# A change to a kernel

A Trainium2 kernel in Tile for eight cores. Each change is traced through the code before it is run; then its result is given, and at the end why.

## The inputs

From the reference program:

~~~python
kernel_name = 'mk_conv_attn_hybrid_d2_conv_nchw256_r2_8e67aa'
~~~

The reference program's inputs, by name, type and shape, before any split over the cores:

~~~text
x: bfloat16 [2, 128, 32, 32]
L0_conv_gn_weight: bfloat16 [128]
L0_conv_gn_bias: bfloat16 [128]
L0_conv_qkv_weight: bfloat16 [384, 128]
L0_conv_out_weight: bfloat16 [128, 128]
L0_conv_out_bias: bfloat16 [128]
L1_attn_Wk: bfloat16 [128, 128]
L1_attn_bk: bfloat16 [128]
L1_attn_Wq: bfloat16 [128, 128]
L1_attn_bq: bfloat16 [128]
L1_attn_Wv: bfloat16 [128, 128]
L1_attn_bv: bfloat16 [128]
L1_attn_Wr: bfloat16 [128, 128]
L1_attn_br: bfloat16 [128]
L1_ffn_Wr: bfloat16 [128, 8]
L1_ffn_br: bfloat16 [8]
L1_ffn_ln_g: bfloat16 [8, 128]
L1_ffn_ln_b: bfloat16 [8, 128]
L1_ffn_W1: bfloat16 [8, 128, 512]
L1_ffn_b1: bfloat16 [8, 512]
L1_ffn_W2: bfloat16 [8, 512, 128]
L1_ffn_b2: bfloat16 [8, 128]
~~~

## The kernel

This version passes the check below. Parts that the changes do not touch are left out, as marked.

~~~python
import math
import ml_dtypes
import numpy as np
import concourse.bass as bass
from concourse import mybir
AF = mybir.ActivationFunctionType
ALU = mybir.AluOpType
AX = mybir.AxisListType
BF = mybir.dt.bfloat16
F32 = mybir.dt.float32
I32 = mybir.dt.int32
RG = [list(range(8))]
EPS = 1e-5
# ... lines 14 to 16 left out
def kernel(tc, ins, outs):
    nc = tc.nc
    out = outs[0]
    PE, ACT, DVE, POOL, SP = (mybir.EngineType.PE, mybir.EngineType.Activation, mybir.EngineType.DVE,
# ... lines 21 to 25 left out
    cb = np.concatenate([eye, np.ones((128, 128), np.float32), one0, hmask], axis=1)
# ... lines 27 to 29 left out
    cfm = np.concatenate([gmask, hm4, np.full((128, 2), -0.5, np.float32), np.full((128, 1), EPS, np.float32),
                          np.full((128, 9), math.e, np.float32)], axis=1)
# ... lines 32 to 36 left out
    with (
        tc.sbuf_pool(name="const", bufs=1) as cp,
        tc.sbuf_pool(name="work", bufs=2) as wp,
        tc.psum_pool(name="psT", bufs=4) as psT,
        tc.psum_pool(name="psM", bufs=4) as psM,
    ):
        def mm_tile(shape, dt=F32):
            return psM.tile(shape, dt, name="mm", tag="mm")
        def bank(shape):
            return psT.tile(shape, F32, name="t", tag="t")
        def nosync(a, b):
            tc.add_manual_dep(a.ins, b.ins.name,
                              mybir.DependencyInfo(mybir.DependencyClass.NoSync, mybir.DependencyReason.DATA),
                              reason="engine order")
        x_sb = [cp.tile([128, 1024], BF, name=f"x{b}") for b in range(2)]
        xv = ins["x"][:].rearrange("b c h w -> b c (h w)")
        nc.sync.dma_start(out=x_sb[0][:], in_=xv[0])
        cbf = cp.tile([128, 512], BF, name="cbf_sb")
        nc.scalar.dma_start(out=cbf[:, 0:128], in_=cbf_d[:, 0:128])
        qkvw = cp.tile([128, 3, 128], BF, name="qkvw")
        nc.scalar.dma_start(out=qkvw[:], in_=ins["L0_conv_qkv_weight"][:].rearrange("(t p) c -> p t c", p=128))
        nc.scalar.preload_act_table_set("natural_log_exp_and_others")
        ident, onesb, one0b = cbf[:, 0:128], cbf[:, 128:256], cbf[:, 256:384]
        hmask3 = cbf[:, 384:512].rearrange("p (h v) -> p h v", h=8)
        rows = cp.tile([32, 128], BF, name="rows")
        nc.gpsimd.memset(rows[:], 0.0)
        row0 = cp.tile([128, 2, 128], BF, name="row0")
        nc.gpsimd.memset(row0[:], 0.0)
        cf = cp.tile([128, 144], F32, name="cf_sb")
        nc.sync.dma_start(out=cf[:], in_=cf_d[:])
        gmaskf, hm4f, mhalf, epst, etile = cf[:, 0:128], cf[:, 128:132], cf[:, 132:134], cf[:, 134:135], cf[:, 135:143]
        for i, n in enumerate(["L0_conv_gn_weight", "L0_conv_gn_bias"]):
            nc.sync.dma_start(out=rows[i : i + 1, :], in_=ins[n][:].unsqueeze(0))
        nc.sync.dma_start(out=x_sb[1][:], in_=xv[1])
        nc.sync.dma_start(out=cbf[:, 128:512], in_=cbf_d[:, 128:512])
        pid = nc.gpsimd.partition_id()
        rows2 = cp.tile([32, 128], BF, name="rows2")
        nc.gpsimd.memset(rows2[:], 0.0)
        wsm = cp.tile([128, 5, 128], BF, name="wsm")
        for i, n in enumerate(["L0_conv_out_weight", "L1_attn_Wk", "L1_attn_Wq", "L1_attn_Wv", "L1_attn_Wr"]):
            nc.sync.dma_start(out=wsm[:, i, :], in_=ins[n][:])
        nc.sync.dma_start(out=rows2[8:16, :], in_=ins["L1_ffn_ln_g"][:])
        nc.sync.dma_start(out=rows2[16:24, :], in_=ins["L1_ffn_ln_b"][:])
        w1_sb = cp.tile([128, 8, 512], BF, name="w1_sb")
        w2_sb = cp.tile([128, 8, 512], BF, name="w2_sb")
        for hf in range(2):
            nc.sync.dma_start(out=w1_sb[:, 4 * hf : 4 * hf + 4, :],
                              in_=ins["L1_ffn_W1"][4 * hf : 4 * hf + 4].rearrange("e d h -> d e h"))
        for hf in range(2):
            nc.sync.dma_start(out=w2_sb[:, 4 * hf : 4 * hf + 4, :].rearrange("p e (hc d) -> p e hc d", hc=4),
                              in_=ins["L1_ffn_W2"][4 * hf : 4 * hf + 4].rearrange("e (p hc) d -> p e hc d", hc=4))
        xo = cp.tile([128, 2, 128], BF, name="xo")
        def own(b):
            nc.gpsimd.tensor_copy(
                out=xo[:, b, :].unsqueeze(2),
                in_=x_sb[b][:].rearrange("p (d j) -> p d j", j=8)[:, :, bass.ds(pid, 1)])
        own(0)
        nc.gpsimd.dma_start(out=row0[0:1, 0, :], in_=ins["L0_conv_out_bias"][:].unsqueeze(0))
        own(1)
        nc.gpsimd.dma_start(out=row0[0:1, 1, :], in_=ins["L1_attn_bq"][:].unsqueeze(0))
        for i, n in enumerate(["L1_attn_br", "L1_attn_bv"]):
            nc.gpsimd.dma_start(out=rows2[i : i + 1, :], in_=ins[n][:].unsqueeze(0))
        esl = cp.tile([128, 2, 128], BF, name="esl")
        nc.gpsimd.dma_start(out=esl[:].rearrange("p e t -> p (e t)"), in_=esel_d[:])
        b1_sb = cp.tile([128, 512], BF, name="b1_sb")
        for g in range(4):
            nc.gpsimd.dma_start(out=b1_sb[32 * g : 32 * g + 8, :], in_=ins["L1_ffn_b1"][:])
        wr_sb = cp.tile([128, 8], BF, name="wr_sb")
        nc.gpsimd.dma_start(out=wr_sb[:], in_=ins["L1_ffn_Wr"][:])
        fbr = cp.tile([128, 8], BF, name="fbr")
        nc.gpsimd.dma_start(out=fbr[:], in_=ins["L1_ffn_br"][:].unsqueeze(0).broadcast_to([128, 8]))
        b2_sb = cp.tile([8, 128], BF, name="b2_sb")
        nc.gpsimd.dma_start(out=b2_sb[:], in_=ins["L1_ffn_b2"][:])
        ez = [cp.tile([128, 4, 2, 48], BF, name=f"ez{b}") for b in range(2)]
        va = [cp.tile([128, 8, 17], BF, name=f"va{b}") for b in range(2)]
        for b in range(2):
            nc.gpsimd.memset(ez[b][:], 0.0)
            nc.gpsimd.memset(va[b][:, :, 16:17], 1.0)
        identf = cp.tile([128, 128], F32, name="identf")
        nc.gpsimd.tensor_copy(out=identf[:], in_=ident)
# ... lines 117 to 183 stand in the diff
                    kt = 4 * i + t
# ... lines 185 to 207 stand in the diff
                                 start=(kt == 0 and h == 0), stop=(kt == 7 and h == 3))
        def normalise(po, on):
# ... lines 210 to 241 stand in the diff
            nc.vector.memset(mpad[:], 0.0)
            mh = wp.tile([128, 4, 2], F32, name="mh", bufs=1)
            for h in range(4):
                for i in range(2):
                    s = bank([128, 512])
                    nc.tensor.matmul(s[:], lhsT=q[32 * h : 32 * h + 32, :], rhs=k[32 * h : 32 * h + 32, 512 * i : 512 * i + 512],
                                     start=True, stop=True)
                    nc.vector.tensor_reduce(out=mh[:, h, i : i + 1], in_=s[:], axis=AX.X, op=ALU.max, negate=True)
            nc.vector.tensor_tensor(out=mpad[:, :, 0:1], in0=mh[:, :, 0:1], in1=mh[:, :, 1:2], op=ALU.min)
            pm = mm_tile([128, 128], BF)
            nc.tensor.transpose(pm[:], mpad[:].rearrange("p h i -> p (h i)"), ident)
            mT = wp.tile([128, 128], BF, name="mT", bufs=1)
            nc.vector.tensor_copy(out=mT[:], in_=pm[:])
            pt_sb = wp.tile([128, 8, 4, 128], BF, name="pT2", bufs=1)
            for h in range(4):
                for i in range(2):
                    t = bank([128, 4, 128])
                    nc.tensor.matmul(t[:], lhsT=onesb[32 * h : 32 * h + 1, :],
                                     rhs=mT[32 * h : 32 * h + 1, :].unsqueeze(1).broadcast_to([1, 4, 128]),
                                     start=True, stop=False)
                    for j in range(4):
                        kt = 4 * i + j
                        nc.tensor.matmul(t[:, j, :], lhsT=k[32 * h : 32 * h + 32, 128 * kt : 128 * kt + 128],
                                         rhs=q[32 * h : 32 * h + 32, :], start=False, stop=(j == 3))
                    nc.scalar.activation(out=pt_sb[:, 4 * i : 4 * i + 4, h, :], in_=t[:], func=AF.Exp)
            po = mm_tile([128, 4, 33])
            for h in range(4):
                pv_mm(po, pt_sb, v, h, range(8))
            normalise(po, on)
        def rstd(b, dst, var, act):
            if act:
                nc.scalar.activation(out=dst, in_=var, func=AF.Ln, bias=epst)
                nc.scalar.activation(out=dst, in_=dst, func=AF.Exp, scale=-0.5)
# ... lines 275 to 309 stand in the diff
            nc.vector.tensor_scalar(out=dg[:], in0=ident, scalar1=nm[:, 0:1], scalar2=None, op0=ALU.mult)
            nc.tensor.matmul(pkq[:, 0, :], lhsT=onesb, rhs=dg[:], start=False, stop=True)
# ... lines 312 to 317 stand in the diff
            pc = mm_tile([128, 17])
            for s in range(2):
                for qd in range(4):
# ... lines 321 to 327 stand in the diff
                (recv,) = cc.sems
# ... lines 329 to 360 stand in the diff
            nc.vector.tensor_reduce(out=cs[:].unsqueeze(2), in_=cw[:].rearrange("p s v -> p v s"), axis=AX.X, op=ALU.add)
            rz = wp.tile([128, 1], F32, name="rz")
            nc.vector.reciprocal(rz[:], cs[:, 16:17])
# ... lines 364 to 373 stand in the diff
            nc.vector.tensor_add(out=t2[:], in0=po2[:], in1=t1[:])
            st = wp.tile([128, 6], F32, name="st2")
            nc.vector.bn_stats(st[:], t2[:])
            mv = wp.tile([128, 2], F32, name="mv2")
            nc.vector.bn_aggr(mv[:], st[:])
            ve = wp.tile([128, 2], F32, name="ve2")
            nc.vector.tensor_scalar(out=ve[:, 0:1], in0=mv[:, 1:2], scalar1=1.0 + EPS, scalar2=EPS * EPS, op0=ALU.mult, op1=ALU.add)
            nc.vector.tensor_scalar(out=ve[:, 1:2], in0=mv[:, 1:2], scalar1=1.0, scalar2=EPS, op0=ALU.mult, op1=ALU.add)
# ... lines 382 to 406 stand in the diff
            nc.vector.tensor_add(out=L[:], in0=pl[:], in1=fbr[:])
            top = wp.tile([128, 8], F32, name="top")
            nc.vector.max(top[:], L[:])
            nb = wp.tile([128, 1], F32, name="nb")
            nc.vector.tensor_scalar(out=nb[:], in0=top[:, 0:1], scalar1=top[:, 1:2], scalar2=-0.5, op0=ALU.add, op1=ALU.mult)
# ... lines 412 to 470 stand in the diff
            with tc.collective(replica_groups=RG, shared_outs=[allx[:]], sems=1) as cc:
# ... lines 472 to 533 stand in the diff
~~~

## The check

Each version is built for the chip and then run in the instruction-level simulator with its race detector on. The run must end, and the outputs must be finite and agree with the reference within bounds. A version can fail by a data race, a semaphore race, a deadlock, NaN or inf, wrong values, a read of memory that it has not written, or a refusal by the build. The simulator fills memory that was never written with NaN and refuses most reads of bytes that still belong to an earlier tile. Tile gives a tile its slot at its first write; tiles of one tag take their slots in the order in which the code first writes them, while other ready work may be reordered; a deadlock over slots is found when the kernel is built. The race detector takes semaphore waits and drains, with what follows from them, as order. Queue order serves between TensorE's matmuls and transposes, except in the row-tile case below; on another engine it does not order a compute instruction's write after an earlier compute instruction's read, whatever the distance. It also counts as data races, when nothing orders them, two engines on one PSUM bank and 32-partition quadrant, reads included; two matmuls from different row tiles of one tiling mode into one bank and quadrant; and two Pool instructions in which different Q7 cores both read or both write the same 16 partitions, the cores being counted from each operand's start partition. A wait on an engine's compute instruction covers its earlier compute instructions. Most reads of SBUF or PSUM bytes last written under another tensor's name are refused, padding included.

## Change 1, to the kernel above

~~~diff
--- before.py
+++ after.py
@@ -117,67 +117,79 @@
         wrf = cp.tile([128, 8], F32, name="wrf")
         nc.gpsimd.tensor_copy(out=wrf[:], in_=wr_sb[:])
         wqkvT = cp.tile([128, 3, 128], BF, name="wqkvT")
-        pt = mm_tile([128, 3, 128], BF)
-        for t in range(3):
-            nc.tensor.transpose(pt[:, t, :], qkvw[:, t, :], ident)
-        nc.scalar.activation(
-            out=wqkvT[:].rearrange("c t (n i) -> c n t i", n=4),
-            in_=pt[:].rearrange("c t p -> c (t p)").rearrange("c (n t i) -> c n t i", n=4, t=3),
-            func=AF.Copy)
         cols = cp.tile([128, 32], F32, name="cols")
-        pt = mm_tile([128, 32], BF)
-        nc.tensor.transpose(pt[:], rows[:], ident[0:32, 0:32])
-        nc.vector.tensor_copy(out=cols[:], in_=pt[:])
         gbb = cp.tile([128, 1], BF, name="gbb")
-        nc.vector.tensor_copy(out=gbb[:], in_=cols[:, 1:2])
-        pt = mm_tile([128, 2])
-        nc.tensor.matmul(pt[:, 0:1], lhsT=wqkvT[:, 0, :], rhs=gbb[:], start=True, stop=True)
-        nc.tensor.matmul(pt[:, 1:2], lhsT=wqkvT[:, 2, :], rhs=gbb[:], start=True, stop=True)
         beta = cp.tile([128, 2], F32, name="beta")
-        nc.vector.tensor_copy(out=beta[:], in_=pt[:])
+        def s_w1():
+            pt = mm_tile([128, 3, 128], BF)
+            for t in range(3):
+                nc.tensor.transpose(pt[:, t, :], qkvw[:, t, :], ident)
+            nc.scalar.activation(
+                out=wqkvT[:].rearrange("c t (n i) -> c n t i", n=4),
+                in_=pt[:].rearrange("c t p -> c (t p)").rearrange("c (n t i) -> c n t i", n=4, t=3),
+                func=AF.Copy)
+            yield
+            pt = mm_tile([128, 32], BF)
+            nc.tensor.transpose(pt[:], rows[:], ident[0:32, 0:32])
+            nc.vector.tensor_copy(out=cols[:], in_=pt[:])
+            nc.vector.tensor_copy(out=gbb[:], in_=cols[:, 1:2])
+            yield
+            pt = mm_tile([128, 2])
+            nc.tensor.matmul(pt[:, 0:1], lhsT=wqkvT[:, 0, :], rhs=gbb[:], start=True, stop=True)
+            nc.tensor.matmul(pt[:, 1:2], lhsT=wqkvT[:, 2, :], rhs=gbb[:], start=True, stop=True)
+            nc.vector.tensor_copy(out=beta[:], in_=pt[:])
+            yield
         INV = 1.0 / math.sqrt(128.0)
-        K, V, Q, FLAG = [None] * 2, [None] * 2, [None] * 2, [None] * 2
-        def gn(b):
+        K, V, Q, XN, FLAG, ON, T1, PKQ, ALLP, QT, R2 = ([None, None] for _ in range(11))
+        PT = [cp.tile([128, 8, 4, 128], BF, name=f"pT{b}") for b in range(2)]
+        def s_gn(b):
             st = wp.tile([128, 2, 6], F32, name="gst")
-            for i in range(2):
-                nc.vector.bn_stats(st[:, i, :], x_sb[b][:, 512 * i : 512 * i + 512])
             mv = wp.tile([128, 2], F32, name="gmv")
+            nc.vector.bn_stats(st[:, 0, :], x_sb[b][:, 0:512])
+            if b == 1:
+                yield
+            nc.vector.bn_stats(st[:, 1, :], x_sb[b][:, 512:1024])
             nc.vector.bn_aggr(mv[:], st[:])
             nc.vector.scalar_tensor_tensor(out=mv[:, 1:2], in0=mv[:, 0:1], scalar=mv[:, 0:1], in1=mv[:, 1:2],
                                            op0=ALU.mult, op1=ALU.add)
+            yield
             pg = mm_tile([128, 2])
             nc.tensor.matmul(pg[:], lhsT=gmaskf, rhs=mv[:], start=True, stop=True)
+            yield
             gs = wp.tile([128, 4], F32, name="gs")
             nc.vector.tensor_copy(out=gs[:, 0:2], in_=pg[:])
             nc.vector.scalar_tensor_tensor(out=gs[:, 2:3], in0=gs[:, 0:1], scalar=gs[:, 0:1], in1=gs[:, 1:2],
                                            op0=ALU.mult, op1=ALU.subtract)
-            nc.scalar.activation(out=gs[:, 3:4], in_=gs[:, 2:3], func=AF.Ln, scale=-1.0, bias=epst)
-            nc.scalar.activation(out=gs[:, 3:4], in_=gs[:, 3:4], func=AF.Exp, scale=-0.5)
+            if b == 0:
+                nc.scalar.activation(out=gs[:, 3:4], in_=gs[:, 2:3], func=AF.Ln, scale=-1.0, bias=epst)
+                nc.scalar.activation(out=gs[:, 3:4], in_=gs[:, 3:4], func=AF.Exp, scale=-0.5)
+            else:
+                nc.gpsimd.tensor_scalar(out=gs[:, 3:4], in0=gs[:, 2:3], scalar1=-1.0, scalar2=EPS, op0=ALU.mult, op1=ALU.add)
+                nc.gpsimd.tensor_tensor(out=gs[:, 3:4], in0=gs[:, 3:4], in1=mhalf[:, 0:1], op=ALU.pow)
+            yield
             nc.vector.tensor_mul(out=gs[:, 3:4], in0=gs[:, 3:4], in1=cols[:, 0:1])
             xno = wp.tile([128, 128], BF, name="xno")
             xn = wp.tile([128, 1024], BF, name="xn")
-            for o, i in ((xn[:, 0:512], x_sb[b][:, 0:512]), (xno[:], xo[:, b, :]), (xn[:, 512:1024], x_sb[b][:, 512:1024])):
-                nc.vector.tensor_scalar(out=o, in0=i, scalar1=gs[:, 0:1], scalar2=gs[:, 3:4], op0=ALU.subtract, op1=ALU.mult)
-            return xn, xno
-        def qkv(b, xn, xno):
             q = wp.tile([128, 128], BF, name="q")
             k = wp.tile([128, 1024], BF, name="k")
             v = wp.tile([128, 8, 4, 33], BF, name="v")
             nc.gpsimd.memset(v[:, :, :, 32:33], 1.0)
-            for i in range(2):
-                pk = mm_tile([128, 512])
-                nc.tensor.matmul(pk[:], lhsT=wqkvT[:, 1, :], rhs=xn[:, 512 * i : 512 * i + 512], start=True, stop=True)
-                if b == 0 and i == 0:
-                    nc.scalar.activation(out=k[:, 512 * i : 512 * i + 512], in_=pk[:], func=AF.Copy)
-                else:
-                    nc.vector.tensor_copy(out=k[:, 512 * i : 512 * i + 512], in_=pk[:])
-                if i == 0:
-                    pq = mm_tile([128, 128])
-                    nc.tensor.matmul(pq[:], lhsT=wqkvT[:, 0, :], rhs=xno[:], start=True, stop=True)
-                    nc.vector.tensor_scalar(out=q[:], in0=pq[:], scalar1=beta[:, 0:1], scalar2=INV, op0=ALU.add, op1=ALU.mult)
-            K[b], V[b], Q[b] = k, v, q
-        def vproj(b, xn):
-            v = V[b]
+            K[b], V[b], Q[b], XN[b] = k, v, q, xn
+            ps = []
+            for o, i, w in ((xn[:, 0:512], x_sb[b][:, 0:512], 1), (xno[:], xo[:, b, :], 0), (xn[:, 512:1024], x_sb[b][:, 512:1024], 1)):
+                nc.vector.tensor_scalar(out=o, in0=i, scalar1=gs[:, 0:1], scalar2=gs[:, 3:4], op0=ALU.subtract, op1=ALU.mult)
+                p = mm_tile([128, 512 if w else 128])
+                nc.tensor.matmul(p[:], lhsT=wqkvT[:, w, :], rhs=o, start=True, stop=True)
+                ps.append(p)
+            nc.scalar.activation(out=k[:, 0:512], in_=ps[0][:], func=AF.Copy)
+            nc.vector.tensor_scalar(out=q[:], in0=ps[1][:], scalar1=beta[:, 0:1], scalar2=INV, op0=ALU.add, op1=ALU.mult)
+            if b == 0:
+                nc.scalar.activation(out=k[:, 512:1024], in_=ps[2][:], func=AF.Copy)
+            else:
+                nc.vector.tensor_copy(out=k[:, 512:1024], in_=ps[2][:])
+            yield
+        def s_v(b):
+            xn, v = XN[b], V[b]
             for i in range(2):
                 pv = mm_tile([128, 4, 128])
                 for t in range(4):
@@ -185,23 +197,44 @@
                     nc.tensor.matmul(pv[:, t, :], lhsT=xn[:, 128 * kt : 128 * kt + 128], rhs=wqkvT[:, 2, :],
                                      start=True, stop=True)
                 o, a = v[:, 4 * i : 4 * i + 4, :, 0:32], pv[:].rearrange("p t (h d) -> p t h d", h=4)
-                if i == 0:
+                if b == 0 and i == 0:
                     nc.scalar.activation(out=o, in_=a, func=AF.Copy)
                 else:
                     nc.vector.tensor_copy(out=o, in_=a)
-        def flag(b):
-            mq = wp.tile([128, 2], F32, name="mq")
+                yield
+        def s_flag(b):
+            mq = wp.tile([128, 3], F32, name="mq")
+            nc.vector.tensor_reduce(out=mq[:, 1:2], in_=K[b][:, 0:512], axis=AX.X, op=ALU.max, apply_absolute_value=True)
+            yield
+            nc.vector.tensor_reduce(out=mq[:, 2:3], in_=K[b][:, 512:1024], axis=AX.X, op=ALU.max, apply_absolute_value=True)
             nc.vector.tensor_reduce(out=mq[:, 0:1], in_=Q[b][:], axis=AX.X, op=ALU.max, apply_absolute_value=True)
-            nc.vector.tensor_reduce(out=mq[:, 1:2], in_=K[b][:], axis=AX.X, op=ALU.max, apply_absolute_value=True)
+            nc.vector.tensor_tensor(out=mq[:, 1:2], in0=mq[:, 1:2], in1=mq[:, 2:3], op=ALU.max)
             mp = wp.tile([128, 1], F32, name="mp")
             nc.vector.tensor_mul(out=mp[:], in0=mq[:, 0:1], in1=mq[:, 1:2])
+            yield
             pf = mm_tile([1, 4])
             nc.tensor.matmul(pf[:], lhsT=mp[:], rhs=hm4f, start=True, stop=True)
+            yield
             mx = wp.tile([1, 1], F32, name="mx")
             nc.vector.tensor_reduce(out=mx[:], in_=pf[:], axis=AX.X, op=ALU.max)
             fl = cp.tile([1, 1], I32, name=f"fl{b}")
             nc.vector.tensor_scalar(out=fl[:], in0=mx[:], scalar1=SAFE, scalar2=None, op0=ALU.is_gt)
-            FLAG[b] = nc.values_load(fl[:], engines=(PE, ACT, DVE))
+            FLAG[b] = fl
+            yield
+        def s_t(b):
+            k, q = K[b], Q[b]
+            for i in range(2):
+                for pr in range(2):
+                    ts = [bank([128, 4, 128]) for _ in range(2)]
+                    for j in range(4):
+                        kt = 4 * i + j
+                        for hh in range(2):
+                            h = 2 * pr + hh
+                            nc.tensor.matmul(ts[hh][:, j, :], lhsT=k[32 * h : 32 * h + 32, 128 * kt : 128 * kt + 128],
+                                             rhs=q[32 * h : 32 * h + 32, :], start=True, stop=True)
+                    for hh in range(2):
+                        nc.scalar.activation(out=PT[b][:, 4 * i : 4 * i + 4, 2 * pr + hh, :], in_=ts[hh][:], func=AF.Exp)
+                    yield
         def pv_mm(po, pt_sb, v, h, kts):
             for kt in kts:
                 nc.tensor.matmul(po[:, h, :], lhsT=pt_sb[:, kt, h, :], rhs=v[:, kt, h, :],
@@ -210,32 +243,20 @@
             rc = wp.tile([128, 4], F32, name="rc")
             nc.vector.reciprocal(rc[:].unsqueeze(2), po[:, :, 32:33])
             nc.vector.tensor_tensor(out=on[:], in0=po[:, :, 0:32], in1=rc[:].unsqueeze(2).broadcast_to([128, 4, 32]), op=ALU.mult)
-        def attn(b):
-            k, v, q = K[b], V[b], Q[b]
-            pt_sb = wp.tile([128, 8, 4, 128], BF, name="pT")
-            steps = [(pr, i) for i in range(2) for pr in range(2)]
-            for n, (pr, i) in enumerate(steps):
-                ts = [bank([128, 4, 128]) for _ in range(2)]
-                for j in range(4):
-                    kt = 4 * i + j
-                    for hh in range(2):
-                        h = 2 * pr + hh
-                        nc.tensor.matmul(ts[hh][:, j, :], lhsT=k[32 * h : 32 * h + 32, 128 * kt : 128 * kt + 128],
-                                         rhs=q[32 * h : 32 * h + 32, :], start=True, stop=True)
-                for hh in range(2):
-                    nc.scalar.activation(out=pt_sb[:, 4 * i : 4 * i + 4, 2 * pr + hh, :], in_=ts[hh][:], func=AF.Exp)
-            return pt_sb
-        def attn_pv(b, pt_sb):
-            v = V[b]
+        def s_pv(b):
             po = mm_tile([128, 4, 33])
-            for pr, i in [(pr, i) for i in range(2) for pr in range(2)]:
-                for hh in range(2):
-                    pv_mm(po, pt_sb, v, 2 * pr + hh, range(4 * i, 4 * i + 4))
+            for i in range(2):
+                for h in range(4):
+                    pv_mm(po, PT[b], V[b], h, range(4 * i, 4 * i + 4))
+                yield
             on = wp.tile([128, 4, 32], BF, name="on")
             normalise(po, on)
-            with tc.If(FLAG[b] > 0):
+            ON[b] = on
+            yield
+            fl = nc.values_load(FLAG[b][:], engines=(PE, ACT, DVE))
+            with tc.If(fl > 0):
                 attn_safe(b, on)
-            return on
+            yield
         def attn_safe(b, on):
             k, v, q = K[b], V[b], Q[b]
             mpad = wp.tile([128, 4, 32], BF, name="mpad", bufs=1)
@@ -275,35 +296,83 @@
             else:
                 nc.vector.tensor_scalar(out=dst, in0=var, scalar1=EPS, scalar2=None, op0=ALU.add)
                 nc.gpsimd.tensor_tensor(out=dst, in0=dst, in1=mhalf[:, 0:1], op=ALU.pow)
-        def proj(b, on):
+        wsmT = cp.tile([128, 5, 128], BF, name="wsmT")
+        cols2 = cp.tile([128, 32], F32, name="cols2")
+        bvb = cp.tile([128, 1], BF, name="bvb")
+        dconst = cp.tile([128, 1], F32, name="dconst")
+        gd = cp.tile([128, 8], F32, name="gd")
+        M = cp.tile([128, 8, 128], BF, name="M")
+        wt = cp.tile([128, 8, 512], BF, name="wt")
+        woT, wkT, wrT = wsmT[:, 0, :], wsmT[:, 1, :], wsmT[:, 4, :]
+        wkqvT = wsmT[:, 1:4, :]
+        def s_w2():
+            pt = mm_tile([128, 5, 128], BF)
+            for t in range(5):
+                nc.tensor.transpose(pt[:, t, :], wsm[:, t, :], ident)
+            nc.vector.tensor_copy(out=wsmT[:], in_=pt[:])
+            yield
+            pt = mm_tile([128, 32], BF)
+            nc.tensor.transpose(pt[:], rows2[:], ident[0:32, 0:32])
+            nc.vector.tensor_copy(out=cols2[:], in_=pt[:])
+            nc.vector.tensor_copy(out=bvb[:], in_=cols2[:, 1:2])
+            nc.gpsimd.tensor_tensor(out=gd[:], in0=cols2[:, 16:24], in1=cols2[:, 8:16], op=ALU.subtract)
+            nc.gpsimd.tensor_scalar(out=gd[:], in0=gd[:], scalar1=1.0 / 128, scalar2=1.0, op0=ALU.mult, op1=ALU.mult)
+            for e in range(8):
+                nc.gpsimd.tensor_scalar(out=M[:, e, :], in0=ident, scalar1=cols2[:, 8 + e : 9 + e], scalar2=gd[:, e : e + 1],
+                                        op0=ALU.mult, op1=ALU.add)
+            yield
+            pt = mm_tile([128, 1])
+            nc.tensor.matmul(pt[:], lhsT=wrT, rhs=bvb[:], start=True, stop=True)
+            nc.vector.tensor_add(out=dconst[:], in0=pt[:], in1=cols2[:, 0:1])
+            yield
+        def s_wf():
+            for r in range(2):
+                pw = [bank([128, 512]) for _ in range(4)]
+                for g in range(4):
+                    nc.tensor.matmul(pw[g][:], lhsT=esl[32 * g : 32 * g + 8, r, :], rhs=b1_sb[32 * g : 32 * g + 8, :],
+                                     start=True, stop=False)
+                yield
+                for g in range(4):
+                    e = 4 * r + g
+                    nc.tensor.matmul(pw[g][:], lhsT=M[:, e, :], rhs=w1_sb[:, e, :], start=False, stop=True)
+                    nc.scalar.activation(out=wt[:, e, :], in_=pw[g][:], func=AF.Copy)
+                    yield
+        def s_chain(b):
             pot = mm_tile([128, 128], BF)
-            nc.tensor.transpose(pot[:], on[:].rearrange("p h d -> p (h d)"), ident)
-            oT = wp.tile([128, 128], BF, name="oT")
-            nc.vector.tensor_scalar(out=oT[:], in0=pot[:], scalar1=beta[:, 1:2], scalar2=None, op0=ALU.add)
+            nc.tensor.transpose(pot[:], ON[b][:].rearrange("p h d -> p (h d)"), ident)
             p1 = mm_tile([128, 128])
             nc.tensor.matmul(p1[:], lhsT=xo[:, b, :], rhs=ident, start=True, stop=False)
             nc.tensor.matmul(p1[:], lhsT=one0b, rhs=row0[:, 0, :], start=False, stop=False)
+            oT = wp.tile([128, 128], BF, name="oT")
+            nc.vector.tensor_scalar(out=oT[:], in0=pot[:], scalar1=beta[:, 1:2], scalar2=None, op0=ALU.add)
+            yield
             nc.tensor.matmul(p1[:], lhsT=oT[:], rhs=woT, start=False, stop=True)
             st = wp.tile([128, 6], F32, name="st1")
             nc.vector.bn_stats(st[:], p1[:])
             mv = wp.tile([128, 2], F32, name="mv1")
             nc.vector.bn_aggr(mv[:], st[:])
             rs = wp.tile([128, 1], F32, name="rs1")
-            rstd(b, rs[:], mv[:, 1:2], b == 1)
+            t1 = wp.tile([128, 128], F32, name="t1")
+            T1[b] = t1
+            if b == 1:
+                nc.scalar.activation(out=rs[:], in_=mv[:, 1:2], func=AF.Ln, bias=epst)
+                nc.scalar.activation(out=rs[:], in_=rs[:], func=AF.Exp, scale=-0.5)
+            else:
+                nc.vector.tensor_scalar(out=rs[:], in0=mv[:, 1:2], scalar1=EPS, scalar2=None, op0=ALU.add)
+                nc.gpsimd.tensor_tensor(out=rs[:], in0=rs[:], in1=mhalf[:, 0:1], op=ALU.pow)
+                nc.vector.tensor_scalar(out=t1[:], in0=p1[:], scalar1=dconst[:, 0:1], scalar2=None, op0=ALU.add)
+            yield
             tn = wp.tile([128, 128], BF, name="tn")
             nc.vector.tensor_scalar(out=tn[:], in0=p1[:], scalar1=mv[:, 0:1], scalar2=rs[:, 0:1], op0=ALU.subtract, op1=ALU.mult)
-            t1 = wp.tile([128, 128], F32, name="t1")
-            if b == 0:
-                nc.vector.tensor_scalar(out=t1[:], in0=p1[:], scalar1=dconst[:, 0:1], scalar2=None, op0=ALU.add)
-            else:
+            if b == 1:
                 nc.scalar.activation(out=t1[:], in_=p1[:], func=AF.Identity, bias=dconst[:, 0:1])
-            return t1, tn
-        def lin_a(b, tn):
+            yield
             pkT = mm_tile([128, 128])
             nc.tensor.matmul(pkT[:], lhsT=wkT, rhs=tn[:], start=True, stop=True)
             pkq = mm_tile([128, 3, 128])
             nc.tensor.matmul(pkq[:], lhsT=tn[:], rhs=wkqvT, start=True, stop=False)
             nc.tensor.matmul(pkq[:, 1, :], lhsT=one0b, rhs=row0[:, 1, :], start=False, stop=False)
+            PKQ[b] = pkq
             nm = wp.tile([128, 1], BF, name="nm")
             nc.vector.tensor_reduce(out=nm[:], in_=pkT[:], axis=AX.X, op=ALU.max, negate=True)
             dg = wp.tile([128, 128], BF, name="dg")
@@ -312,6 +381,7 @@
             pay = wp.tile([128, 18], F32, name="pay")
             nc.vector.tensor_copy(out=va[b][:, :, 0:16], in_=pkq[:, 2, :].rearrange("p (h v) -> p h v", h=8))
             nc.vector.tensor_copy(out=pay[:, 17:18], in_=nm[:])
+            yield
             nc.scalar.activation(out=ez[b][:, :, :, 0:16],
                                  in_=pkq[:, 0, :].rearrange("p (q s i) -> p q s i", q=4, s=2), func=AF.Exp)
             ezf = ez[b][:].rearrange("p q s i -> p (q s i)")
@@ -321,7 +391,8 @@
                     nc.tensor.matmul(pc[32 * qd : 32 * qd + 32, :], lhsT=ezf[:, 96 * qd + 32 * s : 96 * qd + 32 * s + 32],
                                      rhs=va[b][:, 2 * qd + s, :], start=(s == 0), stop=(s == 1))
             nc.vector.tensor_copy(out=pay[:, 0:17], in_=pc[:])
-            return pkq, pay
+            ALLP[b] = xchg(pay)
+            yield
         def xchg(pay):
             allp = wp.tile([128, 8, 18], F32, name="allp")
             with tc.collective(replica_groups=RG, shared_outs=[allp[:]], sems=1) as cc:
@@ -329,32 +400,38 @@
                 cc.remote_dma_broadcast_einops(allp[:], pay[:], remote_sem=recv, repeat="R p f -> S p R f")
                 cc.wait_inc(recv, 16, acquire=[allp[:]])
             return allp
-        def qsoft(b, pkq):
+        def s_q(b):
+            pkq = PKQ[b]
             qm = wp.tile([128, 8], F32, name="qm")
             q3 = pkq[:, 1, :].rearrange("p (h c) -> p h c", h=8)
             nc.vector.tensor_reduce(out=qm[:].unsqueeze(2), in_=q3, axis=AX.X, op=ALU.max)
             qe = wp.tile([128, 8, 16], F32, name="qe")
             nc.vector.tensor_tensor(out=qe[:], in0=q3, in1=qm[:].unsqueeze(2).broadcast_to([128, 8, 16]), op=ALU.subtract)
-            ex = nc.scalar.activation(out=qe[:], in_=qe[:], func=AF.Exp)
+            nc.scalar.activation(out=qe[:], in_=qe[:], func=AF.Exp)
+            yield
             qs = wp.tile([128, 8], F32, name="qs")
             nc.vector.tensor_reduce(out=qs[:].unsqueeze(2), in_=qe[:], axis=AX.X, op=ALU.add)
             nc.vector.reciprocal(qs[:], qs[:])
             qn = wp.tile([128, 8, 16], BF, name="qn")
             nc.vector.tensor_tensor(out=qn[:], in0=qe[:], in1=qs[:].unsqueeze(2).broadcast_to([128, 8, 16]), op=ALU.mult)
+            yield
             pqt = mm_tile([128, 128], BF)
             nc.tensor.transpose(pqt[:], qn[:].rearrange("p h c -> p (h c)"), ident)
             qT = wp.tile([128, 128], BF, name="qT")
             nc.vector.tensor_copy(out=qT[:], in_=pqt[:])
-            return qT, ex
-        def lin_b(b, allp, qT, t1):
+            QT[b] = qT
+            yield
+        def s_b(b):
+            allp, qT, t1 = ALLP[b], QT[b], T1[b]
             nM = wp.tile([128, 1], F32, name="nM")
             nc.vector.tensor_reduce(out=nM[:], in_=allp[:, :, 17], axis=AX.X, op=ALU.min)
             w = wp.tile([128, 8], F32, name="w")
+            nc.vector.tensor_scalar(out=w[:], in0=allp[:, :, 17], scalar1=-1.0, scalar2=nM[:, 0:1], op0=ALU.mult, op1=ALU.add)
             if b == 0:
-                nc.scalar.activation(out=w[:], in_=allp[:, :, 17], func=AF.Exp, scale=-1.0, bias=nM[:, 0:1])
+                nc.scalar.activation(out=w[:], in_=w[:], func=AF.Exp)
             else:
-                nc.vector.tensor_scalar(out=w[:], in0=allp[:, :, 17], scalar1=-1.0, scalar2=nM[:, 0:1], op0=ALU.mult, op1=ALU.add)
                 nc.gpsimd.tensor_tensor(out=w[:], in0=etile, in1=w[:], op=ALU.pow)
+            yield
             cw = wp.tile([128, 8, 17], F32, name="cw")
             nc.vector.tensor_tensor(out=cw[:], in0=allp[:, :, 0:17], in1=w[:].unsqueeze(2).broadcast_to([128, 8, 17]), op=ALU.mult)
             cs = wp.tile([128, 17], F32, name="cs")
@@ -364,10 +441,12 @@
             cblk = wp.tile([128, 8, 16], BF, name="cblk")
             nc.vector.scalar_tensor_tensor(out=cblk[:], in0=cs[:, 0:16].unsqueeze(1).broadcast_to([128, 8, 16]), scalar=rz[:, 0:1],
                                            in1=hmask3, op0=ALU.mult, op1=ALU.mult)
+            yield
             pa = mm_tile([128, 128])
             nc.tensor.matmul(pa[:], lhsT=cblk[:].rearrange("p h v -> p (h v)"), rhs=qT[:], start=True, stop=True)
             a_sb = wp.tile([128, 128], BF, name="a_sb")
             nc.vector.tensor_copy(out=a_sb[:], in_=pa[:])
+            yield
             po2 = mm_tile([128, 128])
             nc.tensor.matmul(po2[:], lhsT=wrT, rhs=a_sb[:], start=True, stop=True)
             t2 = wp.tile([128, 128], F32, name="t2")
@@ -382,25 +461,28 @@
             sc = wp.tile([128, 2], F32, name="sc2")
             if b == 0:
                 nc.scalar.activation(out=sc[:], in_=ve[:], func=AF.Ln)
-                lx = nc.scalar.activation(out=sc[:], in_=sc[:], func=AF.Exp, scale=-0.5)
+                nc.scalar.activation(out=sc[:], in_=sc[:], func=AF.Exp, scale=-0.5)
             else:
                 nc.gpsimd.tensor_tensor(out=sc[:, 0:1], in0=ve[:, 0:1], in1=mhalf[:, 0:1], op=ALU.pow)
                 nc.gpsimd.tensor_tensor(out=sc[:, 1:2], in0=ve[:, 1:2], in1=mhalf[:, 0:1], op=ALU.pow)
-                lx = None
+            yield
             xf = wp.tile([128, 128], BF, name="xf")
             nc.vector.tensor_scalar(out=xf[:], in0=t2[:], scalar1=mv[:, 0:1], scalar2=sc[:, 0:1], op0=ALU.subtract, op1=ALU.mult)
             pxt = mm_tile([128, 128], BF)
             nc.tensor.transpose(pxt[:], xf[:], ident)
+            u = wp.tile([128, 128], F32, name="u")
+            nc.vector.tensor_scalar(out=u[:], in0=t2[:], scalar1=mv[:, 0:1], scalar2=sc[:, 1:2], op0=ALU.subtract, op1=ALU.mult)
             xT = wp.tile([128, 128], BF, name="xT")
             nc.vector.tensor_scalar(out=xT[:], in0=pxt[:], scalar1=1.0, scalar2=None, op0=ALU.add)
-            return t2, mv, sc, xT, lx
-        def router(b, t2, mv, sc, first_gelu_after):
-            u = wp.tile([128, 128], F32, name="u")
-            nc.vector.tensor_scalar(out=u[:], in0=t2[:], scalar1=mv[:, 0:1], scalar2=sc[:, 1:2], op0=ALU.subtract, op1=ALU.mult)
+            R2[b] = [t2, u, xT, None, None]
+            yield
+        def s_r(b):
+            t2, u = R2[b][:2]
             put = mm_tile([128, 128])
             nc.tensor.transpose(put[:], u[:], identf[:])
             uT = wp.tile([128, 128], F32, name="uT")
             nc.vector.tensor_copy(out=uT[:], in_=put[:])
+            yield
             pl = mm_tile([128, 8])
             nc.tensor.matmul(pl[:], lhsT=uT[:], rhs=wrf[:], start=True, stop=True)
             L = wp.tile([128, 8], F32, name="L")
@@ -412,59 +494,52 @@
             mk = wp.tile([128, 8], F32, name="mk")
             nc.vector.tensor_scalar(out=mk[:], in0=L[:], scalar1=top[:, 1:2], scalar2=0.5, op0=ALU.is_ge, op1=ALU.mult)
             th = wp.tile([128, 8], F32, name="th")
-            ti = nc.scalar.activation(out=th[:], in_=L[:], func=AF.Tanh, bias=nb[:, 0:1])
-            for d in first_gelu_after:
-                nosync(ti, d)
+            nc.scalar.activation(out=th[:], in_=L[:], func=AF.Tanh, bias=nb[:, 0:1])
+            yield
             g = wp.tile([128, 8], F32, name="g")
             nc.vector.scalar_tensor_tensor(out=g[:], in0=th[:], scalar=1.0, in1=mk[:], op0=ALU.add, op1=ALU.mult)
+            R2[b][3] = g
             pgt = mm_tile([8, 128])
             nc.tensor.transpose(pgt[:], g[:], identf[:])
             gT = wp.tile([8, 128], BF, name="gT")
             nc.vector.tensor_copy(out=gT[:], in_=pgt[:])
+            yield
             pb = mm_tile([128, 128])
             nc.tensor.matmul(pb[:], lhsT=gT[:], rhs=b2_sb[:], start=True, stop=True)
             acc = wp.tile([128, 128], F32, name="acc")
             nc.vector.tensor_add(out=acc[:], in0=pb[:], in1=t2[:])
-            return g, acc
-        wt = cp.tile([128, 8, 512], BF, name="wt")
-        M = cp.tile([128, 8, 128], BF, name="M")
-        def wfold(r):
-            pw = [bank([128, 512]) for _ in range(4)]
-            for g in range(4):
-                nc.tensor.matmul(pw[g][:], lhsT=esl[32 * g : 32 * g + 8, r, :], rhs=b1_sb[32 * g : 32 * g + 8, :],
-                                 start=True, stop=False)
-            for g in range(4):
-                e = 4 * r + g
-                nc.tensor.matmul(pw[g][:], lhsT=M[:, e, :], rhs=w1_sb[:, e, :], start=False, stop=True)
-                if g % 2 == 0:
-                    nc.scalar.activation(out=wt[:, e, :], in_=pw[g][:], func=AF.Copy)
-                else:
-                    nc.vector.tensor_copy(out=wt[:, e, :], in_=pw[g][:])
-        def moe(b, xT, after, gacc):
-            hbs = []
-            pys = []
+            R2[b][4] = acc
+            yield
+        HB = {}
+        def s_up(b):
+            xT = R2[b][2]
             for e in range(8):
                 ph = bank([128, 4, 128])
                 for hc in range(4):
                     nc.tensor.matmul(ph[:, hc, :], lhsT=wt[:, e, :].rearrange("c (p hc) -> c hc p", hc=4)[:, hc, :], rhs=xT[:],
                                      start=True, stop=True)
-                hb = wp.tile([128, 4, 128], BF, name="hb", bufs=4)
-                gi = nc.scalar.activation(out=hb[:], in_=ph[:], func=AF.Gelu)
-                for d in after:
-                    nosync(gi, d)
-                if e == 0:
-                    g, acc = gacc()
+                hb = wp.tile([128, 4, 128], BF, name="hb", bufs=6)
+                nc.scalar.activation(out=hb[:], in_=ph[:], func=AF.Gelu)
+                HB[b, e] = hb
+                yield
+        OB = [None, None]
+        def s_dn(b):
+            for e in range(8):
+                g, acc = R2[b][3:5]
                 py = mm_tile([128, 128])
                 for hc in range(4):
-                    nc.tensor.matmul(py[:], lhsT=hb[:, hc, :], rhs=w2_sb[:, e, 128 * hc : 128 * hc + 128],
+                    nc.tensor.matmul(py[:], lhsT=HB[b, e][:, hc, :], rhs=w2_sb[:, e, 128 * hc : 128 * hc + 128],
                                      start=(hc == 0), stop=(hc == 3))
                 if e < 7:
                     nc.vector.scalar_tensor_tensor(out=acc[:], in0=py[:], scalar=g[:, e : e + 1], in1=acc[:], op0=ALU.mult, op1=ALU.add)
                 else:
                     ob = wp.tile([128, 128], BF, name="ob")
                     nc.vector.scalar_tensor_tensor(out=ob[:], in0=py[:], scalar=g[:, e : e + 1], in1=acc[:], op0=ALU.mult, op1=ALU.add)
+                    OB[b] = ob
+                yield
+        def s_out(b):
             pf = mm_tile([128, 128], BF)
-            nc.tensor.transpose(pf[:], ob[:], ident)
+            nc.tensor.transpose(pf[:], OB[b][:], ident)
             fin = wp.tile([128, 128], BF, name="fin")
             nc.vector.tensor_copy(out=fin[:], in_=pf[:])
             allx = wp.tile([128, 8, 128], BF, name="allx")
@@ -472,62 +547,35 @@
                 (recv,) = cc.sems
                 cc.remote_dma_broadcast_einops(allx[:], fin[:], remote_sem=recv, repeat="R p f -> S p R f")
                 cc.wait_inc(recv, 16, acquire=[allx[:]])
+            yield
             fo = wp.tile([128, 128, 8], BF, name="fo")
             od = out[b].rearrange("c h w -> c (h w)")
-            nc.vector.tensor_copy(out=fo[:, 0:64, :].rearrange("p d j -> p j d"), in_=allx[:, :, 0:64])
-            nc.scalar.activation(out=fo[:, 64:128, :].rearrange("p d j -> p j d"), in_=allx[:, :, 64:128], func=AF.Copy)
-            for i, eng in enumerate((nc.sync, nc.scalar)):
-                eng.dma_start(out=od[:, 512 * i : 512 * i + 512], in_=fo[:, 64 * i : 64 * i + 64, :].rearrange("p d j -> p (d j)"))
-        n0 = gn(0)
-        qkv(0, *n0)
-        pt0 = attn(0)
-        n1 = gn(1)
-        qkv(1, *n1)
-        vproj(0, n0[0])
-        flag(0)
-        wsmT = cp.tile([128, 5, 128], BF, name="wsmT")
-        pt = mm_tile([128, 5, 128], BF)
-        for t in range(5):
-            nc.tensor.transpose(pt[:, t, :], wsm[:, t, :], ident)
-        nc.vector.tensor_copy(out=wsmT[:], in_=pt[:])
-        woT, wkT, wrT = wsmT[:, 0, :], wsmT[:, 1, :], wsmT[:, 4, :]
-        wkqvT = wsmT[:, 1:4, :]
-        cols2 = cp.tile([128, 32], F32, name="cols2")
-        pt = mm_tile([128, 32], BF)
-        nc.tensor.transpose(pt[:], rows2[:], ident[0:32, 0:32])
-        nc.vector.tensor_copy(out=cols2[:], in_=pt[:])
-        bvb = cp.tile([128, 1], BF, name="bvb")
-        nc.vector.tensor_copy(out=bvb[:], in_=cols2[:, 1:2])
-        dconst = cp.tile([128, 1], F32, name="dconst")
-        pt = mm_tile([128, 1])
-        nc.tensor.matmul(pt[:], lhsT=wrT, rhs=bvb[:], start=True, stop=True)
-        nc.vector.tensor_add(out=dconst[:], in0=pt[:], in1=cols2[:, 0:1])
-        gd = cp.tile([128, 8], F32, name="gd")
-        nc.gpsimd.tensor_tensor(out=gd[:], in0=cols2[:, 16:24], in1=cols2[:, 8:16], op=ALU.subtract)
-        nc.gpsimd.tensor_scalar(out=gd[:], in0=gd[:], scalar1=1.0 / 128, scalar2=1.0, op0=ALU.mult, op1=ALU.mult)
-        for e in range(8):
-            nc.gpsimd.tensor_scalar(out=M[:, e, :], in0=ident, scalar1=cols2[:, 8 + e : 9 + e], scalar2=gd[:, e : e + 1],
-                                    op0=ALU.mult, op1=ALU.add)
-        on0 = attn_pv(0, pt0)
-        t10, tn0 = proj(0, on0)
-        pkq0, pay0 = lin_a(0, tn0)
-        allp0 = xchg(pay0)
-        pt1 = attn(1)
-        vproj(1, n1[0])
-        flag(1)
-        qT0, ex0 = qsoft(0, pkq0)
-        on1 = attn_pv(1, pt1)
-        t11, tn1 = proj(1, on1)
-        pkq1, pay1 = lin_a(1, tn1)
-        allp1 = xchg(pay1)
-        qT1, ex1 = qsoft(1, pkq1)
-        t20, mv0, sc0, xT0, lx0 = lin_b(0, allp0, qT0, t10)
-        pre = nc.scalar.preload_act_table_set("gelu_and_others")
-        nosync(pre, ex1)
-        nosync(pre, lx0)
-        t21, mv1, sc1, xT1, _ = lin_b(1, allp1, qT1, t11)
-        for r in range(2):
-            wfold(r)
-        after = [pre]
-        moe(0, xT0, after, lambda: router(0, t20, mv0, sc0, after))
-        moe(1, xT1, after, lambda: router(1, t21, mv1, sc1, after))
+            for i in range(2):
+                o, a = fo[:, 64 * i : 64 * i + 64, :].rearrange("p d j -> p j d"), allx[:, :, 64 * i : 64 * i + 64]
+                if i == 0 or b == 0:
+                    nc.vector.tensor_copy(out=o, in_=a)
+                else:
+                    nc.scalar.activation(out=o, in_=a, func=AF.Copy)
+                nc.sync.dma_start(out=od[:, 512 * i : 512 * i + 512], in_=fo[:, 64 * i : 64 * i + 64, :].rearrange("p d j -> p (d j)"))
+            yield
+        live = {}
+        def go(*names):
+            for n in names:
+                n, _, c = n.partition("*")
+                if n not in live:
+                    f, a = n.rstrip("01"), n[len(n.rstrip("01")):]
+                    live[n] = globals_[f](int(a)) if a else globals_[f]()
+                for _ in range(int(c or 1)):
+                    next(live[n], None)
+        globals_ = dict(gn=s_gn, w=s_w1, v=s_v, fl=s_flag, t=s_t, pv=s_pv, ww=s_w2, wf=s_wf, ch=s_chain, q=s_q, b=s_b,
+                        r=s_r, up=s_up, dn=s_dn, out=s_out)
+        with tc.manual_schedule(engines={PE, ACT, DVE}):
+            go("w", "gn0", "w", "gn0", "w", "gn0", "gn1", "gn0")
+            go("v0", "t0", "gn1", "v0", "t0", "gn1", "gn1", "t0", "fl0", "t0", "gn1", "pv0", "fl0", "t1", "ww", "fl0", "fl0", "t1")
+            go("pv0", "pv0", "pv0", "ch0", "v1", "ww", "ch0", "t1", "ww", "v1", "ch0", "fl1", "ch0", "fl1*3", "t1", "ch0", "pv1", "q0")
+            go("wf", "pv1*3", "ch1", "q0", "ch1", "q0", "wf", "ch1", "wf", "ch1", "wf", "ch1", "wf", "q1", "b0", "wf", "q1", "b0", "q1", "b0", "wf")
+            go("b0*2", "wf", "b0", "wf", "wf", "r0")
+            nc.scalar.preload_act_table_set("gelu_and_others")
+            go("wf", "b1", "up0", "r0", "up0", "b1", "r0", "up0", "r0", "dn0", "b1", "up0", "dn0", "b1", "up0", "dn0", "b1", "up0", "dn0", "b1")
+            go("up0", "dn0", "r1", "up0", "dn0", "r1", "up1", "dn0", "r1", "up1", "dn0", "r1", "up1")
+            go("dn1", "up1", "out0", "dn1", "up1", "dn1", "up1", "dn1", "up1", "dn1", "up1", "dn1", "dn1", "dn1", "out1", "out0", "out1")
~~~

### Trace

1. The hunks in order:
 - Setup work (`wqkvT`, `cols`, `beta`) becomes the generator `s_w1`, on tag "mm".
 - `gn` and `qkv` merge into `s_gn`; for b=1 the rstd goes to Pool, and three "mm" tiles are held at once.
 - `vproj` becomes `s_v`; `flag` becomes `s_flag`, with `mq` widened to [128, 3] and the K reduction split.
 - `attn` becomes `s_t`, writing the const tiles `PT[b]` and using tag "t".
 - `attn_pv` becomes `s_pv`, with `values_load` and `tc.If` as its last piece.
 - `proj`/`lin_a` become `s_chain`; `s_w2` holds the second weight setup; `wfold` becomes `s_wf`, on four "t" banks.
 - `qsoft`, `lin_b`, `router` and `moe` become `s_q`, `s_b`, `s_r`, `s_up`, `s_dn`, `s_out`; "hb" goes from 4 to 6 buffers.
 - The `nosync` edges go. `go(...)` now gives the order inside `tc.manual_schedule(engines={PE, ACT, DVE})`.

2. Names in `go`. For "gn0", `n.rstrip("01")` gives "gn" and argument 0. For "w", the argument is empty and `s_w1()` is called. "pv1*3" partitions to "pv1" and 3. A generator advanced too often gives None through `next(live[n], None)`. Is `wqkvT` shadowed by `wkqvT = wsmT[:, 1:4, :]`? The spellings differ (q-k against k-q), so `s_gn` and `s_v` read the first weight tile.

3. First trips. "w" writes `wqkvT`, "gn0" makes statistics, the second "w" writes `cols`, the second "gn0" writes `pg`, the third "w" writes `beta`, the third "gn0" makes rstd, then "gn1" does its first `bn_stats`, and the fourth "gn0" makes K, Q, XN. `cols[:, 0:1]` and `beta[:, 0:1]` are written before that piece. `gn1` has five pieces: one on line 1 of the order and four on line 2. The first "t1" follows the fifth, so `K[1]` is set.

4. New Pool operands: `gs`, `mhalf` and `etile` are SBUF tiles, so Pool touches no PSUM. For b=1, `gs[:, 3:4]` is written by the first Pool op and read in place by the second on the same partitions and core split. Nothing illegal appears there.

5. The PV group: `s_pv` runs i=0 over heads 0 to 3, then i=1. `start=(kt == 0 and h == 0)` is given once. The other heads find their bits clear and overwrite, as the Trainium skill on PSUM states. The last matmul is kt=7, h=3, so `stop` falls on the last one. Values are unaffected.

6. `s_flag`: mq[:,1] is reduced in piece 1, mq[:,2] and mq[:,0] in piece 2, then the maximum. All three columns are written before being read. Line 2 has four "fl0" entries, so `FLAG[0]` is set before the If of "pv0", which is on line 3. For b=1, "fl1" then "fl1*3" complete the flag before the If.

7. Tag "mm", 4 slots. Long-lived tiles are `po`, `p1` and `pkq`. On line 3, `p1` is live from "ch0" piece 1 to piece 3, with "v1" and "ww" tiles between that are each read out in their own piece. `pkq` is live from "ch0" piece 4 until "q0" piece 1, with `pf`, `pc` and `po` between. At the largest point `pkq`, `po` and one short tile are live, so a free slot remains. Slots come from a free pool, so this closes on the count.

8. Tag "t", 4 slots (`tc.psum_pool(name="psT", bufs=4)`). `s_t` takes two banks per piece and both are read by Exp in that same piece, so they are released in order. `s_wf` differs: `pw = [bank([128, 512]) for _ in range(4)]` is followed by four matmuls with `start=True, stop=False`, then `yield`. The first piece therefore first-writes all four banks and reads none. The ACT copies out of `pw[0]` to `pw[3]` come in pieces 2 to 5. Does any other user of "t" come between pieces 1 and 5?

9. Line 4 begins `go("wf", "pv1*3", "ch1", "q0", "ch1", "q0", "wf", ...`. The first "wf" is piece 1. "pv1" has already had one piece at the end of line 3 (i=0). Its pieces are: 1 for i=0, 2 for i=1, 3 for `normalise`, 4 for `values_load` and `with tc.If(fl > 0): attn_safe(b, on)`. So "pv1*3" runs 2, 3 and 4, and the If body is emitted directly after `wf` piece 1.

10. The body of `attn_safe` holds `s = bank([128, 512])` written by a PE matmul eight times, then `t = bank([128, 4, 128])` eight times. Both use tag "t". The first `s` needs a slot, but the four are held by `pw[0..3]`. Each `pw[g]` is released only after its `nc.scalar.activation(out=wt[:, e, :], in_=pw[g][:], func=AF.Copy)`, which waits on the PE matmul with `M[:, e, :]`; both stand in later "wf" pieces.

11. Could those later pieces run first? PE and ACT are both in `manual_schedule(engines={PE, ACT, DVE})`, whose order is the emitted one, and the If also involves PE and ACT. An If is a discrete unit that outside instructions cannot enter. So PE must finish the If before the M matmul of `pw[0]`, while the If's first matmul waits for that matmul's ACT reader. The cycle is: `s` needs a slot, the slot needs `wf` piece 2, and piece 2 stands behind the If on PE. The branch being untaken at run time does not help, because slots for the body are assigned when the kernel is built.

12. Does the If of "pv0" share this? It is on line 3, before any "wf". "t1" pieces before it are whole, with both banks read by Exp. It finds free banks, so only the second If is caught. In the earlier version `wfold` came after both attentions and read its banks out in the same call, so no such overlap existed.

13. Remaining places, briefly. "wf" gets 7 advances on line 4 and 3 on line 5, ten in all, so `wt` is complete before "up0". Four "r0" advances precede the first "dn0", so g and acc exist. "up0" leads "dn0" by at most a few tiles against 6 "hb" slots. Each `up` bank is read by Gelu in its own piece. No other lockup shows.

14. Weighing: names, flag, PV group and "mm" slots close. The one certain fault is that four "t" banks are held by `wf` piece 1 across the b=1 safe branch, which itself asks for "t" banks ahead of the releases on the same fixed-order engines. The forecast is a slot deadlock found at the build, ahead of any simulated race or value. The remaining doubt is how freely `manual_schedule` may move PE work past the If.

Verdict before the run: it deadlocks (chance of passing: 10 in 100).

### Result

The version deadlocked.

~~~text
concourse.bass_interp.DeadlockException: Deadlock detected!
Tile t_712 (needed by I-708, BassTileConditionalBlock from kernel.py::257) is waiting for a slot of tag 't' (without tag= or offset=, a tile's tag is its name) of pool 'psT' (bufs=4); all of that tag's slots are held by t_675, t_676, t_677, t_678.
If the tiles on a line above must be live at the same time, raise bufs= for their tag or give some of them another tag.
Core 0, ins I-835, InstMatmult from kernel.py::342 deadlocked waiting for instruction I-833, InstTensorTensor from kernel.py::245 to complete in instruction I-835
Core 0, ins I-835, InstMatmult from kernel.py::342 deadlocked waiting for instruction I-708, BassTileConditionalBlock from kernel.py::257 to start in instruction I-835
Core 0, ins I-835, InstMatmult from kernel.py::342 deadlocked waiting for instruction I-799, InstMatmult from kernel.py::240 to start in instruction I-835
Core 0, ins I-837, InstMatmult from kernel.py::344 deadlocked waiting for instruction I-835, InstMatmult from kernel.py::342 to start in instruction I-837
Core 0, ins I-838, InstMatmult from kernel.py::345 deadlocked waiting for instruction I-837, InstMatmult from kernel.py::344 to start in instruction I-838
Core 0, ins I-838, InstMatmult from kernel.py::345 deadlocked waiting for instruction I-835, InstMatmult from kernel.py::342 to start in instruction I-838
Core 0, ins I-840, InstTensorScalarPtr from kernel.py::347 deadlocked waiting for instruction I-835, InstMatmult from kernel.py::342 to complete in instruction I-840
Core 0, ins I-840, InstTensorScalarPtr from kernel.py::347 deadlocked waiting for instruction I-708, BassTileConditionalBlock from kernel.py::257 to start in instruction I-840
Core 0, ins I-840, InstTensorScalarPtr from kernel.py::347 deadlocked waiting for instruction I-799, InstMatmult from kernel.py::240 to start in instruction I-840
Core 0, ins I-842, InstTensorReduce from kernel.py::413 deadlocked waiting for instruction I-8
~~~

## Trying a fix

Steps 8 to 11 found it: t_712 in I-708, the If, waits for 'psT' slots held by t_675 to t_678, `pw`. The "wf" before "pv1*3" must follow it. Separately, "ch0" piece 2 reads `dconst` before "ww" piece 3 writes it. The message is cut at I-8.

~~~diff
--- before.py
+++ after.py
@@ -573,6 +573,6 @@
             go("w", "gn0", "w", "gn0", "w", "gn0", "gn1", "gn0")
             go("v0", "t0", "gn1", "v0", "t0", "gn1", "gn1", "t0", "fl0", "t0", "gn1", "pv0", "fl0", "t1", "ww", "fl0", "fl0", "t1")
-            go("pv0", "pv0", "pv0", "ch0", "v1", "ww", "ch0", "t1", "ww", "v1", "ch0", "fl1", "ch0", "fl1*3", "t1", "ch0", "pv1", "q0")
-            go("wf", "pv1*3", "ch1", "q0", "ch1", "q0", "wf", "ch1", "wf", "ch1", "wf", "ch1", "wf", "q1", "b0", "wf", "q1", "b0", "q1", "b0", "wf")
+            go("pv0", "pv0", "pv0", "ch0", "v1", "ww*2", "ch0", "t1", "v1", "ch0", "fl1", "ch0", "fl1*3", "t1", "ch0", "pv1", "q0")
+            go("pv1*3", "wf", "ch1", "q0", "ch1", "q0", "wf", "ch1", "wf", "ch1", "wf", "ch1", "wf", "q1", "b0", "wf", "q1", "b0", "q1", "b0", "wf")
             go("b0*2", "wf", "b0", "wf", "wf", "r0")
             nc.scalar.preload_act_table_set("gelu_and_others")
~~~

All "t1" banks are read out before the second If, and `pw` now takes its four banks after it. No other "t" user falls between `s_wf` pieces 1 and 5, or 6 and 10. "ww*2" writes `dconst` before "ch0" piece 2 with `p1` and one short "mm" tile live. The counts of "ww" and "wf" are unchanged. A fault in the long fixed order, or in left-out lines, remains the risk. Chance of passing: 82 in 100.

The patched version passed the check.

The run confirms that the two edited `go` lines together pass the check; neither was run alone, so the `dconst` edit is not proven necessary, and the version was not run on a chip. The patch cures the slot deadlock. It gives up issuing the first "wf" piece ahead of "pv1*3", and "t1" ahead of the last "ww" piece. A full-tag helper that yields before its readers remains in `s_wf`, safe only through the order in `go`.

## Why change 1 failed

The rule, from the message and the code: a slot is freed only when its tile's last access is done, and under `manual_schedule` those accesses, where they are on a listed engine that the block also involves, stay behind a block emitted before them. Before the change, `wfold` was called after both attentions and read its banks out in one call.

A second rule covers `dconst`: a fixed emitted order must place the write of a tile before its read. Before the change, the weight setup stood ahead of `proj`. No run shows how this slip would be reported.

On a chip. The build stops while the instructions are being ordered, so no program exists and nothing reaches a chip.

The trace in hindsight. Steps 8 to 11 decided it, and the message confirms step 11's assumption that the emitted order binds.

Step 9, "emitted directly after `wf` piece 1", is loose: pv1 pieces 2 and 3 lie between. Step 4 is loose as well: `mhalf` and `etile` are not new Pool operands, since the earlier version already gave both to `nc.gpsimd.tensor_tensor`; only the use of `gs` there is new. Step 13, "ten in all", leaves out the "wf" after the table preload, an eleventh advance that does nothing.

Step 14, "The one certain fault", is wrong. "ww" runs once on the order's second line and once before the second "ch0", so `dconst`, written in its third piece, is read by that "ch0" piece (`scalar1=dconst[:, 0:1]`) before any write in emitted order. Step 13 passed over it. The patched version runs all three "ww" pieces before that read.

The doubt about PE work moving past the If is settled.

To carry over. When a helper is split so that it holds slots of a tag across a yield, list what a fixed order emits before the readers that free them, untaken conditional bodies included, and check that it never needs more slots of that tag than remain; with every slot held, it may need none. Check too that each setup piece precedes the first piece that reads its tile.
